# A change to a kernel

A Trainium2 kernel in raw Bass. Each change is traced through the code before it is run; then its result is given, and at the end why.

## The kernel

This version passes the check below. Parts that the changes do not touch are left out, as marked.

~~~python
from contextlib import ExitStack
import numpy as np
import concourse.bass as bass
from concourse import mybir
ALU = mybir.AluOpType
ACT = mybir.ActivationFunctionType
AXX = mybir.AxisListType.X
F32 = mybir.dt.float32
I32 = mybir.dt.int32
I16 = mybir.dt.int16
P = 128
FEATURES = 128
EDGE_FEATURES = 64
TILES = 8
EDGES = TILES * P
HALF = TILES // 2
CHUNK = 512
QUARTERS = CHUNK // P
LEAD = P - EDGE_FEATURES
WINDOW = LEAD + P
STEP = P
TABLES = 4
EPS = 1e-5
LAYERS = 3
GROUPS = [range(q, min(q + 3, TILES)) for q in range(0, TILES, 3)]
ZEROS = 1536
EARLY = 4
RING = 4
def sizes(nodes, edges):
# ... lines 30 to 37 stand in the diff
    ROWW = FEATURES + 1
    TROWS = NP + P
    p_table = nc.dram_tensor("p_table", [NP, FEATURES], F32, kind="Internal").ap()
    g_tables = [nc.dram_tensor(f"g_table{k}", [NP, FEATURES], F32, kind="Internal").ap() for k in range(2)]
    assert NP < 1 << 15
    index16 = nc.dram_tensor("index16", [SUPERS, 2, EDGES], I16, kind="Internal").ap()
    x1_rows = nc.dram_tensor("x1_rows", [NP, FEATURES], F32, kind="Internal").ap()
    dinv_row = nc.dram_tensor("dinv_row", [1, NP], F32, kind="Internal").ap()
    sums = [nc.dram_tensor(f"sums{k}", [TROWS, ROWW], F32, kind="Internal").ap() for k in range(TABLES)]
    whole = ExitStack()
    with whole:
        def sb(name, shape, dt=F32):
            return whole.enter_context(nc.sbuf_tensor(name, shape, dt))
        sem = lambda name: whole.enter_context(nc.semaphore(name))
        carrier = sem("carrier")
        acc = sb("acc", [P, NP])
        dinv = sb("dinv", [P, NP])
# ... lines 55 to 57 left out
        iota_w = sb("iota_w", [P, WINDOW])
# ... lines 59 to 74 left out
        lin1b_r = sb("lin1b_r", [P, FEATURES])
        cols = sb("cols", [P, 2 + 5 * LAYERS])
        bn_s = sb("bn_s", [P, LAYERS])
        bn_b = sb("bn_b", [P, LAYERS])
        bn_t = sb("bn_t", [P, LAYERS])
        bn_d = sb("bn_d", [P, LAYERS])
        first_i = sb("first_i", [1, SUPERS], I32)
# ... lines 82 to 98 stand in the diff
    squares = [(t["w1b"], ins["W1b"]),
               (t["w2x"], ins["W2a"][0:FEATURES, :]), (t["w2g"], ins["W2a"][FEATURES:, :]),
               (t["w2b"], ins["W2b"]), (t["lin0"], ins["lin0_w"]), (t["lin1"], ins["lin1_w"])]
    REST = 16 * (len(squares) + len(rows) + 3)
    SUPERS = index16.shape[0]
    rounds = [(n, min(P, SUPERS - n)) for n in range(0, SUPERS, P)]
    flat = TROWS * (FEATURES + 1) // P
    pieces = [(table, at, min(ZEROS, flat - at)) for table in sums for at in range(0, flat, ZEROS)]
    with ExitStack() as ctx:
        def sb(name, shape, dt=F32):
            return ctx.enter_context(nc.sbuf_tensor(name, shape, dt))
        xc, pr = sb("xc", [P, 2, CHUNK]), sb("pr", [P, 2, QUARTERS, FEATURES])
        whole_index, short_index = sb("whole_index", [P, 2, EDGES], I32), sb("short_index", [P, 2, EDGES], I16)
# ... lines 112 to 119 stand in the diff
        x_in = [sem(f"x_in{b}") for b in range(2)]
        stored = [sem(f"p_stored{b}") for b in range(2)]
        index_in, shortened, index_stored = sem("whole_index_in"), sem("shortened"), sem("index_stored")
        dst_in, steps, reduced = sem("dst_all_in"), sem("wide_steps"), sem("wide_reduced")
        zeroed, cleared = sem("zeroed"), sem("cleared")
        made, multiplied, biased = sem("made"), sem("multiplied"), sem("biased")
        bn, turned, copied, joined = sem("bn"), sem("w_turned"), sem("w_copied"), sem("w_joined")
        turned_w = sb("turned_w", [P, 2, FEATURES])
        ps_w = ctx.enter_context(nc.psum_tensor("ps_w", [P, 2, FEATURES], F32))
        block = ctx.enter_context(nc.Block())
        @block.sync
        def _(sp):
            sp.dma_start(w1x[:, :], ins["W1a"][0:FEATURES, :]).then_inc(weights_in, 16)
            sp.dma_start(b1a_r[:, :], ins["b1a"].rearrange("(a n) -> a n", a=1).to_broadcast([P, FEATURES])).then_inc(weights_in, 16)
            for b in range(2):
                sp.sem_inc(stored[b], 16)
            with sp.Fori(0, NCHUNK // 2) as i:
                for b in range(2):
                    c = i * 2 + b
                    sp.wait_ge(multiplied, c + 1)
                    sp.dma_start(xc[:, b, :], ins["xT"][:, bass.ds(c * CHUNK, CHUNK)]).then_inc(x_in[b], 16)
        @block.gpsimd
        def _(pool):
            nc.gpsimd.memset(ident[:, :], 0.0).then_inc(made, 1)
            nc.gpsimd.memset(triangle[:, :], 1.0).then_inc(made, 1)
            nc.gpsimd.memset(ones[:, :], 1.0)
            nc.gpsimd.memset(t["eps"][:, :], EPS)
            pool.wait_ge(made, 2)
            nc.gpsimd.affine_select(out=ident[:, :], in_=ident[:, :], compare_op=ALU.not_equal, fill=1.0, base=0,
                                    pattern=[[-1, P]], channel_multiplier=1).then_inc(made, 1)
            nc.gpsimd.affine_select(out=triangle[:, :], in_=triangle[:, :], compare_op=ALU.is_ge, fill=0.0, base=0,
                                    pattern=[[-1, P]], channel_multiplier=1).then_inc(made, 1)
            nc.gpsimd.iota(t["iota_w"][:, :], pattern=[[1, WINDOW]], base=0, channel_multiplier=0,
                           allow_small_or_imprecise_dtypes=True).then_inc(made, 1)
            for j, offset in enumerate((-EDGE_FEATURES, LEAD, 0)):
                nc.gpsimd.iota(t["part_node"][:, j:j + 1], pattern=[[0, 1]], base=offset, channel_multiplier=1,
                               allow_small_or_imprecise_dtypes=True).then_inc(made, 1)
            nc.gpsimd.iota(t["starts"][:, :], pattern=[[STEP, NP // STEP]], base=0, channel_multiplier=0,
# ... lines 158 to 164 stand in the diff
                if j > EARLY:
                    pool.wait_ge(multiplied, 2 + (j - EARLY) * NCHUNK // (len(pieces) - EARLY))
                pool.dma_start(table.rearrange("(p a) c -> p (a c)", p=P)[:, at:at + width], dinv[:, 0:width]).then_inc(zeroed, 16)
            pool.wait_ge(steps, 6)
            nc.gpsimd.partition_all_reduce(most[:, :], beyond[:, :], P, bass.bass_isa.ReduceOp.max).then_inc(reduced, 1)
            pool.wait_ge(zeroed, 16 * len(pieces))
        @block.tensor
        def _(pe):
            pe.sem_inc(multiplied, 2)
            pe.wait_ge(weights_in, 32)
            with pe.Fori(0, NCHUNK // 2) as i:
                for b in range(2):
# ... lines 177 to 179 left out
                    for q in range(QUARTERS):
                        last = nc.tensor.matmul(ps[b][:, q, :], xc[:, b, q * P:(q + 1) * P], w1x[:, :], start=True, stop=True)
                    last.then_inc(multiplied, 1)
# ... lines 183 to 186 left out
            for j in range(2):
                last = nc.tensor.matmul(ps_w[:, j, :], turned_w[:, j, :], t["w2g"][:, :], start=True, stop=True)
            last.then_inc(joined, 1)
        @block.vector
        def _(dve):
            nc.vector.memset(dinv[:, 0:ZEROS], 0.0).then_inc(cleared, 1)
            dve.sem_inc(biased, 2)
            dve.wait_ge(dst_in, 32)
            nc.vector.tensor_tensor(place[:, :, :], dst_c[:, :, :], t["first"][:, :].unsqueeze(2).to_broadcast([P, SUPERS, TILES]),
                                    ALU.subtract).then_inc(steps, 1)
            dve.wait_ge(steps, 1)
            places = place[:, :, :].rearrange("p n t -> p (n t)")
            nc.vector.tensor_reduce(ends[:, 0:1], places, AXX, ALU.min).then_inc(steps, 1)
            nc.vector.tensor_reduce(ends[:, 1:2], places, AXX, ALU.max).then_inc(steps, 1)
            dve.wait_ge(steps, 3)
            nc.vector.tensor_scalar(ends[:, 2:3], ends[:, 0:1], -1.0, None, ALU.mult).then_inc(steps, 1)
# ... lines 203 to 214 stand in the diff
                    dve.wait_ge(index_stored, 16 * j)
                nc.vector.tensor_scalar(short_index[0:count, :, :], whole_index[0:count, :, :], 0.0, None, ALU.add).then_inc(shortened, 1)
            nc.vector.memset(dinv[:, ZEROS:], 0.0)
            conv_b, gamma, beta, mean, var = (t["cols"][:, 2 + LAYERS * j:2 + LAYERS * (j + 1)] for j in range(5))
            dve.wait_ge(bn, 1)
            nc.vector.reciprocal(t["bn_d"][:, :], t["bn_t"][:, :]).then_inc(bn, 1)
            dve.wait_ge(bn, 2)
            nc.vector.tensor_tensor(t["bn_s"][:, :], t["bn_d"][:, :], gamma, ALU.mult).then_inc(bn, 1)
            nc.vector.tensor_tensor(t["bn_t"][:, :], conv_b, mean, ALU.subtract).then_inc(bn, 1)
            dve.wait_ge(bn, 4)
            nc.vector.tensor_tensor(t["bn_d"][:, :], t["bn_t"][:, :], t["bn_s"][:, :], ALU.mult).then_inc(bn, 1)
            dve.wait_ge(bn, 5)
            nc.vector.tensor_tensor(t["bn_b"][:, :], t["bn_d"][:, :], beta, ALU.add)
            dve.wait_ge(weights_in, 32)
            with dve.Fori(0, NCHUNK // 2) as i:
                for b in range(2):
                    c = i * 2 + b
                    dve.wait_ge(multiplied, c + 3)
                    dve.wait_ge(stored[b], (i + 1) * 16)
                    nc.vector.tensor_tensor(pr[:, b, :, :], ps[b][:, :, :],
                                            b1a_r[:, :].unsqueeze(1).to_broadcast([P, QUARTERS, FEATURES]),
# ... lines 236 to 241 stand in the diff
            act.dma_start(t["first"][:, :], ins["first"].to_broadcast([P, SUPERS])).then_inc(dst_in, 16)
            act.dma_start(t["cols"][:, :], ins["cols"]).then_inc(rest_in, 16)
            for j, (n, count) in enumerate(rounds):
                if j > 0:
                    act.wait_ge(shortened, j)
                for part, name in enumerate(("src_flat", "dst_flat")):
                    act.dma_start(whole_index[0:count, part, :], ins[name].rearrange("a (n e) -> (a n) e", e=EDGES)[n:n + count, :]).then_inc(index_in, 16)
                act.wait_ge(shortened, j + 1)
                act.dma_start(index16[n:n + count, :, :], short_index[0:count, :, :]).then_inc(index_stored, 16)
            for tile, source in squares:
                act.dma_start(tile[:, :], source).then_inc(rest_in, 16)
            for tile, name in rows:
                act.dma_start(tile[:, :], ins[name].rearrange("(a n) -> a n", a=1).to_broadcast([P, FEATURES])).then_inc(rest_in, 16)
# ... lines 255 to 261 stand in the diff
                for b in range(2):
                    c = i * 2 + b
                    act.wait_ge(biased, c + 3)
                    act.dma_start(p_table[bass.ds(c * CHUNK, CHUNK), :].rearrange("(q p) n -> p q n", p=P),
                                  pr[:, b, :, :]).then_inc(stored[b], 16)
            act.wait_ge(turned, 1)
            nc.scalar.activation(turned_w[:, :, :], ps_w[:, :, :], ACT.Copy).then_inc(copied, 1)
# ... lines 269 to 271 left out
            for b in range(2):
                act.wait_ge(stored[b], 16 * (NCHUNK // 2 + 1))
            act.wait_ge(index_stored, 16 * len(rounds))
def each_way(eng, t, program):
    flag = eng.value_load(t["wide"][0:1, 0:1], min_val=0, max_val=1)
    with eng.If(flag):
        program(True)
    with eng.Else():
        program(False)
def visits(eng, wide, n, slot, windows, carrier):
    if not wide:
        yield n, slot, None
        return
    eng.sem_inc(carrier, 1)
    with eng.Fori(0, windows // 2) as v:
        for s in range(2):
            yield n * windows + v * 2 + s, s, v * 2 + s
def message_pass(nc, t, ins, p_table, index16, sums, SUPERS):
    dinv, ident, ones = t["dinv"], t["ident"], t["ones"]
    NP = dinv.shape[1]
    WINDOWS = NP // STEP
    carrier = t["carrier"]
    with ExitStack() as ctx:
        def sb(name, shape, dt=F32):
            return ctx.enter_context(nc.sbuf_tensor(name, shape, dt))
        index_b = sb("index_b", [P, 2, 2, EDGES], I16)
        src_c = sb("src_c", [P, 2, TILES], I32)
        mixed = sb("mixed", [P, 2, EDGES])
        mixed_w = sb("mixed_w", [P, 2, FEATURES])
        pick = sb("pick", [P, 2, EDGES])
# ... lines 302 to 307 left out
        same = sb("same", [P, 2, TILES, P])
        rank = sb("rank", [P, TILES])
        source = sb("source", [P, TILES])
        offset = sb("offset", [P, TILES])
        moved = sb("moved", [P, TILES])
        rows = sb("rows", [P, 2, TILES, FEATURES + 1])
        total = sb("total", [P, 2, TILES, FEATURES + 1])
        target = sb("target", [P, 2, TILES], I32)
        ps_rows = [ctx.enter_context(nc.psum_tensor(f"ps_rows{h}", [P, HALF, FEATURES], F32)) for h in range(2)]
        ps_total = [ctx.enter_context(nc.psum_tensor(f"ps_total{g}", [P, len(group), FEATURES + 1], F32)) for g, group in enumerate(GROUPS)]
        ps_degree = ctx.enter_context(nc.psum_tensor("ps_degree", [P, WINDOW], F32))
        sem = lambda name: ctx.enter_context(nc.semaphore(name))
# ... lines 320 to 325 left out
        same_ready, marked_ready, steps = sem("same_ready"), sem("marked_ready"), sem("steps")
# ... lines 327 to 329 left out
        added = [sem(f"added{k}") for k in range(TABLES)]
# ... lines 331 to 333 left out
        def _(sp):
            def program(wide):
                with sp.Fori(0, SUPERS // 2) as i:
                    for b in range(2):
                        n = i * 2 + b
                        sp.wait_ge(index_free, n + 1)
                        sp.dma_start(index_b[:, b, :, :], index16[bass.ds(n, 1), :, :].to_broadcast([P, 2, EDGES])).then_inc(index_in[b], 16)
                        sp.dma_start(src_c[:, b, :], ins["src_cols"][:, bass.ds(n * TILES, TILES)]).then_inc(index_in[b], 16)
                        sp.wait_ge(attr_free, n + 1)
                        sp.dma_start(mixed[0:EDGE_FEATURES, b, :], ins["attrT"][:, bass.ds(n * EDGES, EDGES)]).then_inc(attr_in[b], 16)
                        for m, s, w in visits(sp, wide, n, b, WINDOWS, carrier):
                            base = w * STEP if wide else sp.value_load(t["first_i"][0:1, bass.ds(n, 1)], min_val=0, max_val=NP - WINDOW)
                            sp.wait_ge(visited, m * 2 + 2)
                            if not wide:
                                sp.dma_start(mixed_w[lead, s, :], p_table[bass.ds(base, LEAD), :]).then_inc(window_in[s], 16)
                            sp.dma_start(window[:, s, :], p_table[bass.ds(base if wide else base + LEAD, P), :]).then_inc(window_in[s], 16)
# ... lines 350 to 353 left out
        def _(dve):
            def pick_out(wide, n, m, s, b, w):
                if wide:
                    nc.vector.tensor_scalar(nodes_w[:, s, 1:2], t["part_node"][:, 2:3], t["starts"][:, bass.ds(w, 1)], None, ALU.add).then_inc(nodes_ready, 1)
                else:
                    nc.vector.tensor_scalar(nodes_w[:, s, :], t["part_node"][:, 0:2], t["first"][:, bass.ds(n, 1)], None, ALU.add).then_inc(nodes_ready, 1)
                dve.wait_ge(nodes_ready, m + 1)
                dve.wait_ge(visited, m * 2 + 2)
                if not wide:
                    nc.vector.tensor_scalar(mixed[lead, s, :], index_b[lead, b, 1, :], nodes_w[lead, s, 0:1], 0.0, ALU.is_equal, ALU.add,
                                            accum_out=degree_c[lead, s, 0:1]).then_inc(picks_ready, 1)
                nc.vector.tensor_scalar(pick[:, s, :], index_b[:, b, 1, :], nodes_w[:, s, 1:2], 0.0, ALU.is_equal, ALU.add,
                                        accum_out=degree_c[:, s, 1:2]).then_inc(picks_ready, 1)
# ... lines 367 to 371 left out
            def compare_sources(n, b):
# ... lines 373 to 375 left out
                for q in range(TILES):
                    last = nc.vector.scalar_tensor_tensor(out=same[:, b, q, :], in0=index_b[:, b, 0, q * P:(q + 1) * P], scalar=source[:, q:q + 1],
# ... lines 378 to 391 left out
            def program(wide):
                with dve.Fori(0, SUPERS // 2) as i:
                    for b in range(2):
                        n = i * 2 + b
                        dve.wait_ge(index_in[b], (i + 1) * 32)
                        if not wide:
                            pick_out(wide, n, n, b, b, None)
                            spread_degrees(wide, n, b)
                        else:
                            dve.wait_ge(attr_free, n + 1)
                        compare_sources(n, b)
                        find_targets(n, b)
                        for m, s, w in visits(dve, wide, n, b, WINDOWS, carrier):
                            if wide:
                                pick_out(wide, n, m, s, b, w)
                                spread_degrees(wide, m, s)
                                add_degrees(wide, m, w * STEP)
                        dve.wait_ge(target_ready, n + 1)
                        dve.sem_inc(index_free, 1)
                        if not wide:
                            add_degrees(wide, n, dve.value_load(t["first_i"][0:1, bass.ds(n, 1)], min_val=0, max_val=NP - WINDOW))
# ... lines 413 to 416 left out
        def _(pe):
            def edges_of(h, q):
                return slice((h * HALF + q) * P, (h * HALF + q + 1) * P)
            def from_both(h, b):
                for q in range(HALF):
                    e = edges_of(h, q)
                    nc.tensor.matmul(ps_rows[h][:, q, :], mixed[:, b, e], mixed_w[:, b, :], start=True, stop=False)
                    last = nc.tensor.matmul(ps_rows[h][:, q, :], pick[:, b, e], window[:, b, :], start=False, stop=True)
# ... lines 425 to 429 left out
            def from_window(h, s):
                for q in range(HALF):
                    last = nc.tensor.matmul(ps_rows[h][:, q, :], pick[:, s, edges_of(h, q)], window[:, s, :],
# ... lines 433 to 440 left out
            def program(wide):
                with pe.Fori(0, SUPERS // 2) as i:
                    for b in range(2):
                        n = i * 2 + b
                        pe.wait_ge(attr_in[b], (i + 1) * 16)
                        if wide:
                            for h in range(2):
                                pe.wait_ge(rows_ready, n * 2 + h + 1)
                                from_attributes(h, b)
                        for m, s, w in visits(pe, wide, n, b, WINDOWS, carrier):
                            pe.wait_ge(window_in[s], (n * (WINDOWS // 2) + (w - s) // 2) * 16 + 16 if wide else i * 32 + 32)
                            pe.wait_ge(picks_ready, m + 1 if wide else m * 2 + 2)
                            for h in range(2):
                                if wide:
                                    from_window(h, s)
                                else:
                                    pe.wait_ge(rows_ready, n * 2 + h + 1)
                                    from_both(h, b)
                                if h == 0:
                                    sum_degrees(wide, m, s)
                        pe.wait_ge(same_ready, n + 1)
                        for g, group in enumerate(GROUPS):
                            pe.wait_ge(rows_ready, n * 2 + group[-1] // HALF + 3)
                            pe.wait_ge(total_ready, n * len(GROUPS) + g + 1)
                            for q in group:
                                last = nc.tensor.matmul(ps_total[g][:, q - group[0], :], same[:, b, q, :], rows[:, b, q, :], start=True, stop=True)
                            last.then_inc(total_done, 1)
                        pe.wait_ge(total_done, (n + 1) * len(GROUPS))
                        pe.sem_inc(attr_free, 1)
# ... lines 470 to 475 left out
        def _(act):
            def program(wide):
                with act.Fori(0, SUPERS // 2) as i:
                    for b in range(2):
                        n = i * 2 + b
                        for h in range(2):
                            last = (n + 1) * WINDOWS - 1 if wide else n
                            act.wait_ge(visited, last * 2 + CREDIT + h + 1)
                            nc.scalar.activation(rows[:, b, h * HALF:(h + 1) * HALF, 0:FEATURES], ps_rows[h][:, :, :], ACT.Relu).then_inc(rows_ready, 1)
                        act.wait_ge(total_free, n + 1)
                        for g, group in enumerate(GROUPS):
                            act.wait_ge(total_done, n * len(GROUPS) + g + 1)
                            nc.scalar.activation(total[:, b, group[0]:group[-1] + 1, :], ps_total[g][:, :, :], ACT.Copy).then_inc(total_ready, 1)
# ... lines 489 to 512 left out
def degree_roots(nc, degree, row):
    with ExitStack() as ctx:
        spread = ctx.enter_context(nc.sbuf_tensor("spread", [P, degree.shape[1] // P], F32))
# ... lines 516 to 550 left out
def update_nodes(nc, t, ins, sums, dinv_row, x1_rows, g_table, NCHUNK):
    ident, dinv, acc = t["ident"], t["dinv"], t["acc"]
    b2a, lin0_b = t["cols"][:, 0:1], t["cols"][:, 1:2]
    spread = [P, QUARTERS, FEATURES]
    carrier = t["carrier"]
    with ExitStack() as ctx:
        def sb(name, shape, dt=F32):
            return ctx.enter_context(nc.sbuf_tensor(name, shape, dt))
# ... lines 559 to 569 left out
        pa, pb, po, pt, pl, pc, pd = (ctx.enter_context(nc.psum_tensor(x, spread, F32)) for x in ("pa", "pb", "po", "pt", "pl", "pc", "pd"))
        flat = lambda ps: ps[:, :, :].rearrange("p q n -> p (q n)")
        sem = lambda name: ctx.enter_context(nc.semaphore(name))
# ... lines 573 to 663 left out
        def _(pe):
            def step(k, live):
                if live(1):
                    c, b, _ = live(1)
                    pe.wait_ge(diagonals, c * 2 + 2)
                    for q in range(QUARTERS):
                        last = nc.tensor.matmul(pa[:, q, :], total[:, b, q, 0:FEATURES], scale_d[:, b, q, :], start=True, stop=True)
# ... lines 671 to 688 left out
                if live(2):
# ... lines 690 to 692 left out
                    for q in range(QUARTERS):
                        last = nc.tensor.transpose(pt[:, q, :], x1[:, b, q, :], ident[:, :])
                    last.then_inc(turned, 1)
                if live(1):
# ... lines 697 to 699 left out
                    for q in range(QUARTERS):
                        last = nc.tensor.matmul(po[:, q, :], mid_c[:, q * P:(q + 1) * P], t["w2b"][:, :], start=True, stop=True)
                    last.then_inc(outed, 1)
            pipeline(pe, NCHUNK, 4, step)
        @block.scalar
        def _(act):
            def step(k, live):
# ... lines 707 to 730 left out
                if live(3):
                    c, b, used = live(3)
                    act.wait_ge(projected, c + 1)
                    nc.scalar.activation(acc[:, bass.ds(c * CHUNK, CHUNK)], flat(pd), ACT.Copy).then_inc(acc_ready, 1)
                    act.wait_ge(g_stored[b], used * 16 + 16)
                    nc.scalar.activation(g_rows[:, b, :, :], pc[:, :, :], ACT.Copy).then_inc(g_ready, 1)
                if live(2):
# ... lines 738 to 741 left out
                    act.dma_start(x1_rows[bass.ds(c * CHUNK, CHUNK), :].rearrange("(q p) n -> p q n", p=P),
                                  x1[:, b, :, :]).then_inc(x1_stored[b], 16)
                if live(3):
                    c, b, _ = live(3)
                    act.wait_ge(g_ready, c + 2)
                    act.dma_start(g_table[bass.ds(c * CHUNK, CHUNK), :].rearrange("(q p) n -> p q n", p=P),
# ... lines 748 to 754 left out
            pipeline(act, NCHUNK, 4, step)
            for b in range(2):
                act.wait_ge(x1_stored[b], NCHUNK // 2 * 16 + 16)
                act.wait_ge(g_stored[b], NCHUNK // 2 * 16 + 16)
# ... lines 759 to 767 left out
        nc.vector.bn_aggr(moments[:, q, :], stats[:, q, :]).then_inc(mom, 1)
    dve.wait_ge(mom, c * QUARTERS + QUARTERS)
def project_chunk(nc, weights, hs_c, ps_rows, ps_cols):
    for q in range(QUARTERS):
        nc.tensor.matmul(ps_rows[:, q, :], hs_c[:, q * P:(q + 1) * P], weights, start=True, stop=True)
    return nc.tensor.matmul(ps_cols, weights, hs_c, start=True, stop=True)
def convolve_semaphores(sem):
# ... lines 775 to 785 stand in the diff
            return ctx.enter_context(nc.sbuf_tensor(f"{name}{layer}", shape, dt))
        src_c, dst_c = sb("gsrc", [P, RING, TILES], I32), sb("gdst", [P, 2, TILES], I32)
        place = sb("place", [P, 2, TILES])
        pick = sb("gpick", [P, 2, TILES, WINDOW])
        rows = sb("grows", [P, RING, TILES, FEATURES])
        ps = [ctx.enter_context(nc.psum_tensor(f"gps{layer}_{b}", [P, WINDOW], F32)) for b in range(2)]
        src_in, dst_in, rows_in = sems["src_in"], sems["dst_in"], sems["rows_in"]
        dst_free, rows_used, placed, picked, added, summed, issued = (
            sems[x] for x in "dst_free rows_used placed picked acc_added summed gathers_issued".split())
        done = layer * SUPERS
        if layer + 1 < LAYERS:
            chunk_end = project_steps(nc, t, ctx, sb, g_next, layer, layer * NCHUNK, chunk_sems)
# ... lines 798 to 833 stand in the diff
                for r in range(RING):
                    n = i * RING + r + done
                    at = bass.ds((i * RING + r) * TILES, TILES)
                    sp.wait_ge(rows_used, n + 1)
                    sp.dma_start(src_c[:, r, :], ins["src_cols"][:, at]).then_inc(src_in[r], 16)
                    sp.wait_ge(dst_free, n + 1)
                    sp.dma_start(dst_c[:, r % 2, :], ins["dst_cols"][:, at]).then_inc(dst_in[r % 2], 16)
        @block.gpsimd
        def _(pool):
            with pool.Fori(0, SUPERS // RING) as i:
                for r in range(RING):
                    pool.wait_ge(src_in[r], (i + done // RING + 1) * 16)
                    pool.sem_inc(issued, 1)
                    for q in range(TILES):
                        pool.indirect_dma_start(rows[:, r, q, :], None, g_table,
                                                bass.IndirectOffsetOnAxis(ap=src_c[:, r, q:q + 1], axis=0)).then_inc(rows_in[r], 16)
        @block.vector
        def _(dve):
            def pick_out(local, m, s, b, w):
                dve.wait_ge(summed, m + 1)
                start, span = (t["first"][:, bass.ds(local, 1)], WINDOW) if w is None else (t["starts"][:, bass.ds(w, 1)], STEP)
                nc.vector.tensor_tensor(place[:, s, :], dst_c[:, b, :], start.to_broadcast([P, TILES]), ALU.subtract).then_inc(placed, 1)
                dve.wait_ge(placed, m + 1)
                for q in range(TILES):
                    last = nc.vector.tensor_scalar(pick[:, s, q, 0:span], t["iota_w"][:, 0:span], place[:, s, q:q + 1], None, ALU.is_equal)
                last.then_inc(picked, 1)
            def add_sums(m, s, base, span):
# ... lines 861 to 909 stand in the diff
            with act.Fori(0, NCHUNK) as c:
                chunk_end["scalar"](act, c)
            chunk_end["stores"](act)
def project_semaphores(sem):
    return {x: sem(x + "_p") for x in "scaled h_ready hs_ready projected g_ready acc_ready g_stored".split()}
def project_steps(nc, t, ctx, sb, g_table, layer, done, sems):
    acc, dinv = t["acc"], t["dinv"]
    spread = [P, QUARTERS, FEATURES]
    t_c, h_c, hs_c, g_rows = sb("t_c", [P, CHUNK]), sb("h_c", [P, CHUNK]), sb("hs_c", [P, CHUNK]), sb("g_rows", spread)
    pr = ctx.enter_context(nc.psum_tensor(f"pr{layer}", spread, F32))
    pc = ctx.enter_context(nc.psum_tensor(f"pc{layer}", [P, CHUNK], F32))
    scaled, h_ready, hs_ready, projected, g_ready, acc_ready, g_stored = (
        sems[x] for x in "scaled h_ready hs_ready projected g_ready acc_ready g_stored".split())
    def vector(dve, c):
        at, n = bass.ds(c * CHUNK, CHUNK), c + done
        nc.vector.tensor_tensor(t_c[:, :], acc[:, at], dinv[:, at], ALU.mult).then_inc(scaled, 1)
        dve.wait_ge(h_ready, n + 1)
        nc.vector.tensor_tensor(hs_c[:, :], h_c[:, :], dinv[:, at], ALU.mult).then_inc(hs_ready, 1)
        dve.wait_ge(projected, n + 1)
        nc.vector.tensor_scalar(acc[:, at], pc[:, :], 0.0, None, ALU.add).then_inc(acc_ready, 1)
    def tensor(pe, c):
        n = c + done
# ... lines 932 to 934 left out
        project_chunk(nc, t["conv"][:, layer + 1, :], hs_c[:, :], pr, pc[:, :]).then_inc(projected, 1)
    def scalar(act, c):
        n = c + done
        act.wait_ge(scaled, n + 1)
        nc.scalar.activation(h_c[:, :], t_c[:, :], ACT.Relu, bias=t["bn_b"][:, layer:layer + 1],
                             scale=t["bn_s"][:, layer:layer + 1]).then_inc(h_ready, 1)
# ... lines 941 to 944 left out
        act.dma_start(g_table[bass.ds(c * CHUNK, CHUNK), :].rearrange("(q p) n -> p q n", p=P), g_rows[:, :, :]).then_inc(g_stored, 16)
    def start(act):
        if layer == 0:
# ... lines 948 to 950 left out
    def stores(act):
        act.wait_ge(g_stored, (done + acc.shape[1] // CHUNK + 1) * 16)
    return {"vector": vector, "tensor": tensor, "scalar": scalar, "stores": stores, "start": start}
def finish_steps(nc, t, ctx, sb, x1_rows, out):
    acc, dinv = t["acc"], t["dinv"]
    spread = [P, QUARTERS, FEATURES]
    layer = LAYERS - 1
    t_c, h_c = sb("t_c", [P, CHUNK]), sb("h_c", [P, CHUNK])
    x1, x1_bias, res, y = sb("x1", spread), sb("x1_bias", spread), sb("res", spread), sb("y", spread)
    stats, moments, dev, inv, shift = norm_tiles(sb)
    ps = ctx.enter_context(nc.psum_tensor("ps_f", spread, F32))
    x1_in, stored, scaled, h_ready, biased, lined, res_ready, stat, stat_seen, mom, dev_ready, inv_ready, shift_ready, y_ready = (
        ctx.enter_context(nc.semaphore(f"{x}_f")) for x in
        "x1_in stored scaled h_ready biased lined res_ready stat stat_seen mom dev_ready inv_ready shift_ready y_ready".split())
    def vector(dve, c):
        at = bass.ds(c * CHUNK, CHUNK)
        nc.vector.tensor_tensor(t_c[:, :], acc[:, at], dinv[:, at], ALU.mult).then_inc(scaled, 1)
        dve.wait_ge(x1_in, c * 16 + 16)
        nc.vector.tensor_tensor(x1_bias[:, :, :], x1[:, :, :], t["lin1b_r"][:, :].unsqueeze(1).to_broadcast(spread), ALU.add).then_inc(biased, 1)
# ... lines 970 to 972 left out
        nc.vector.tensor_tensor(res[:, :, :], ps[:, :, :], x1_bias[:, :, :], ALU.add).then_inc(res_ready, 1)
# ... lines 974 to 978 left out
        nc.vector.scalar_tensor_tensor(out=shift[:, :], in0=moments[:, :, 0], scalar=-1.0, in1=inv[:, :],
                                       op0=ALU.mult, op1=ALU.mult).then_inc(shift_ready, 1)
        dve.wait_ge(shift_ready, c + 1)
        dve.sem_inc(stat_seen, 1)
    def tensor(pe, c):
        pe.wait_ge(h_ready, c + 1)
        for q in range(QUARTERS):
            last = nc.tensor.matmul(ps[:, q, :], h_c[:, q * P:(q + 1) * P], t["lin1"][:, :], start=True, stop=True)
        last.then_inc(lined, 1)
    def scalar(act, c):
        act.dma_start(x1[:, :, :], x1_rows[bass.ds(c * CHUNK, CHUNK), :].rearrange("(q p) n -> p q n", p=P)).then_inc(x1_in, 16)
        act.wait_ge(scaled, c + 1)
        nc.scalar.activation(h_c[:, :], t_c[:, :], ACT.Relu, bias=t["bn_b"][:, layer:layer + 1],
                             scale=t["bn_s"][:, layer:layer + 1]).then_inc(h_ready, 1)
# ... lines 993 to 1008 left out
def kernel(**inputs):
# ... lines 1010 to 1012 left out
    nodes, edges = a["x"].shape[0], a["src"].shape[0]
    NP, SUPERS = sizes(nodes, edges)
    EP = SUPERS * EDGES
    def padded(v, rows, fill=0):
# ... lines 1017 to 1030 left out
    ins = {k[3:]: nc.dram_tensor(k, v.shape, mybir.dt.from_np(v.dtype), kind="ExternalInput").ap() for k, v in arrays.items()}
# ... lines 1032 to 1035 left out
~~~

## The check

Each version is built for the chip and then run in the instruction-level simulator with its race detector on. The run must end, and the outputs must be finite and agree with the reference within bounds. A version can fail by a data race, a semaphore race, a deadlock, NaN or inf, wrong values, a read of memory that it has not written, or a refusal by the build. The simulator fills memory that was never written with NaN and refuses most reads of bytes that still belong to an earlier tile.

## Change 1, to the kernel above

~~~diff
--- before.py
+++ after.py
@@ -30,8 +30,6 @@
     chunks = -(-(nodes + 1 + WINDOW) // CHUNK)
     supers = -(-edges // EDGES)
     return (chunks + chunks % 2) * CHUNK, supers + -supers % RING
-def supers_of_chunk(nodes, edges):
-    return -(-CHUNK * edges // (nodes * EDGES * RING)) * RING
 def build(nc, nodes, edges, ins, out):
     NP, SUPERS = sizes(nodes, edges)
     NCHUNK = NP // CHUNK
@@ -82,17 +80,18 @@
         first = sb("first", [P, SUPERS], I32)
         starts = sb("starts", [P, NP // STEP])
         wide = sb("wide", [P, 1], I32)
-        uneven = sb("uneven", [P, 1], I32)
-        PACE = supers_of_chunk(nodes, edges)
-        setup(nc, locals(), ins, p_table, index16, sums, NP, NCHUNK, TROWS, PACE)
+        ends_at = sb("ends_at", [P, SUPERS // 2], I32)
+        chunk_at = sb("chunk_at", [P, SUPERS // 2], I32)
+        late = sb("late", [P, NCHUNK], I32)
+        setup(nc, locals(), ins, p_table, index16, sums, NP, NCHUNK, TROWS)
         message_pass(nc, locals(), ins, p_table, index16, sums, SUPERS)
         degree_roots(nc, dinv, dinv_row)
         update_nodes(nc, locals(), ins, sums, dinv_row, x1_rows, g_tables[0], NCHUNK)
         convolve_sems, project_sems = convolve_semaphores(sem), project_semaphores(sem)
         for layer in range(LAYERS):
-            convolve(nc, locals(), ins, g_tables[layer % 2], g_tables[(layer + 1) % 2], x1_rows, out, SUPERS, NCHUNK, PACE, layer,
+            convolve(nc, locals(), ins, g_tables[layer % 2], g_tables[(layer + 1) % 2], x1_rows, out, SUPERS, NCHUNK, layer,
                      convolve_sems, project_sems)
-def setup(nc, t, ins, p_table, index16, sums, NP, NCHUNK, TROWS, PACE):
+def setup(nc, t, ins, p_table, index16, sums, NP, NCHUNK, TROWS):
     dinv, ident, ones, triangle = t["dinv"], t["ident"], t["ones"], t["triangle"]
     w1x, b1a_r = t["w1x"], t["b1a_r"]
     rows = [(t["b1b_r"], "b1b"), (t["b2b_r"], "b2b"), (t["lin1b_r"], "lin1_b")]
@@ -112,8 +111,12 @@
         dst_c, place = sb("dst_all", [P, SUPERS, TILES], I32), sb("place_all", [P, SUPERS, TILES])
         ends = sb("ends", [P, 4])
         beyond, most = sb("beyond", [P, 1]), sb("most", [P, 1])
-        paced = sb("paced", [P, -(-SUPERS // PACE), PACE])
-        behind, lag = sb("behind", [P, SUPERS]), sb("lag", [P, 1])
+        PAIRS = SUPERS // 2
+        chunk_no, chunk_end = sb("chunk_no", [P, NCHUNK]), sb("chunk_end", [P, NCHUNK])
+        passed = sb("passed", [P, PAIRS - 1, NCHUNK])
+        full = sb("full", [P, PAIRS + 1])
+        more, drop = sb("more", [P, PAIRS]), sb("drop", [P, SUPERS - 1])
+        worst, good, early = sb("worst", [P, 2]), sb("good", [P, 2]), sb("early", [P, 1])
         ps = [ctx.enter_context(nc.psum_tensor(f"ps{b}", [P, QUARTERS, FEATURES], F32)) for b in range(2)]
         sem = lambda name: ctx.enter_context(nc.semaphore(name))
         weights_in, rest_in = sem("weights_in"), sem("rest_in")
@@ -158,7 +161,9 @@
                            allow_small_or_imprecise_dtypes=True).then_inc(made, 1)
             nc.gpsimd.iota(t["spare"][:, :], pattern=[[0, 1]], base=NP, channel_multiplier=1,
                            allow_small_or_imprecise_dtypes=True).then_inc(made, 1)
-            nc.gpsimd.iota(paced[:, :, :], pattern=[[CHUNK, -(-SUPERS // PACE)], [0, PACE]], base=-CHUNK, channel_multiplier=0,
+            nc.gpsimd.iota(chunk_no[:, :], pattern=[[1, NCHUNK]], base=0, channel_multiplier=0,
+                           allow_small_or_imprecise_dtypes=True).then_inc(made, 1)
+            nc.gpsimd.iota(chunk_end[:, :], pattern=[[CHUNK, NCHUNK]], base=CHUNK, channel_multiplier=0,
                            allow_small_or_imprecise_dtypes=True).then_inc(made, 1)
             pool.wait_ge(cleared, 1)
             for j, (table, at, width) in enumerate(pieces):
@@ -203,12 +208,22 @@
             nc.vector.tensor_scalar(ends[:, 3:4], ends[:, 1:2], float(WINDOW - 1), None, ALU.subtract).then_inc(steps, 1)
             dve.wait_ge(steps, 5)
             nc.vector.tensor_tensor(beyond[:, :], ends[:, 2:3], ends[:, 3:4], ALU.max).then_inc(steps, 1)
-            dve.wait_ge(made, 11)
-            nc.vector.tensor_tensor(behind[:, :], paced[:, :, :].rearrange("p a b -> p (a b)")[:, 0:SUPERS], t["first"][:, :], ALU.subtract).then_inc(steps, 1)
-            dve.wait_ge(steps, 7)
-            nc.vector.tensor_reduce(lag[:, :], behind[:, :], AXX, ALU.max).then_inc(steps, 1)
+            dve.wait_ge(made, 12)
+            pair_first = t["first"][:, :].rearrange("p (n two) -> p n two", two=2)[:, 1:, 0]
+            nc.vector.tensor_tensor(passed[:, :, :], pair_first.unsqueeze(2).to_broadcast([P, PAIRS - 1, NCHUNK]),
+                                    chunk_end[:, :].unsqueeze(1).to_broadcast([P, PAIRS - 1, NCHUNK]), ALU.is_ge).then_inc(steps, 1)
+            nc.vector.memset(full[:, 0:1], 0.0)
+            nc.vector.tensor_tensor(drop[:, :], t["first"][:, 0:SUPERS - 1], t["first"][:, 1:], ALU.subtract).then_inc(steps, 1)
             dve.wait_ge(steps, 8)
-            nc.vector.tensor_scalar(t["uneven"][:, :], lag[:, :], 0.0, None, ALU.is_gt)
+            nc.vector.tensor_reduce(full[:, 1:PAIRS], passed[:, :, :], AXX, ALU.add).then_inc(steps, 1)
+            nc.vector.tensor_reduce(worst[:, 0:1], drop[:, :], AXX, ALU.max).then_inc(steps, 1)
+            dve.wait_ge(steps, 10)
+            nc.vector.tensor_scalar(full[:, PAIRS:], full[:, PAIRS - 1:PAIRS], 0.0, None, ALU.add).then_inc(steps, 1)
+            dve.wait_ge(steps, 11)
+            nc.vector.tensor_tensor(more[:, :], full[:, 1:], full[:, 0:PAIRS], ALU.subtract).then_inc(steps, 1)
+            nc.vector.tensor_scalar(t["chunk_at"][:, :], full[:, 0:PAIRS], 0.0, None, ALU.add)
+            dve.wait_ge(steps, 12)
+            nc.vector.tensor_reduce(worst[:, 1:2], more[:, :], AXX, ALU.max).then_inc(steps, 1)
             for j, (_, count) in enumerate(rounds):
                 dve.wait_ge(index_in, 32 * j + 32)
                 if j > 0:
@@ -236,6 +251,19 @@
                                             ALU.add).then_inc(biased, 1)
             dve.wait_ge(reduced, 1)
             nc.vector.tensor_scalar(t["wide"][:, :], most[:, :], 0.0, None, ALU.is_gt)
+            dve.wait_ge(steps, 13)
+            nc.vector.tensor_scalar(good[:, 0:1], most[:, :], 0.0, None, ALU.is_le).then_inc(steps, 1)
+            nc.vector.tensor_scalar(good[:, 1:2], worst[:, 1:2], 1.0, None, ALU.is_le).then_inc(steps, 1)
+            dve.wait_ge(steps, 15)
+            nc.vector.scalar_tensor_tensor(out=early[:, :], in0=worst[:, 0:1], scalar=0.0, in1=good[:, 0:1],
+                                           op0=ALU.is_le, op1=ALU.mult).then_inc(steps, 1)
+            dve.wait_ge(steps, 16)
+            nc.vector.tensor_tensor(early[:, :], early[:, :], good[:, 1:2], ALU.mult).then_inc(steps, 1)
+            dve.wait_ge(steps, 17)
+            nc.vector.tensor_scalar(t["ends_at"][:, :], more[:, :], early[:, 0:1], None, ALU.mult)
+            nc.vector.tensor_tensor(worst[:, 0:1], full[:, PAIRS:], early[:, :], ALU.mult).then_inc(steps, 1)
+            dve.wait_ge(steps, 18)
+            nc.vector.tensor_scalar(t["late"][:, :], chunk_no[:, :], worst[:, 0:1], None, ALU.is_ge)
         @block.scalar
         def _(act):
             act.dma_start(dst_c[:, :, :].rearrange("p n t -> p (n t)"), ins["dst_cols"]).then_inc(dst_in, 16)
@@ -255,7 +283,7 @@
             act.dma_start(t["conv"][:, :, :], ins["conv_w"].rearrange("l k n -> k l n")).then_inc(rest_in, 16)
             act.dma_start(t["first_i"][:, :], ins["first"]).then_inc(rest_in, 16)
             act.wait_ge(rest_in, REST)
-            act.wait_ge(made, 10)
+            act.wait_ge(made, 12)
             nc.scalar.activation(t["bn_t"][:, :], t["cols"][:, 2 + 4 * LAYERS:2 + 5 * LAYERS], ACT.Sqrt,
                                  bias=t["eps"][:, 0:1]).then_inc(bn, 1)
             with act.Fori(0, NCHUNK // 2) as i:
@@ -775,11 +803,10 @@
     one = "dst_free rows_used placed picked acc_added summed gathers_issued"
     return {**{x: sem(x) for x in one.split()}, "src_in": [sem(f"src_in{r}") for r in range(RING)],
             "dst_in": [sem(f"dst_in{b}") for b in range(2)], "rows_in": [sem(f"rows_in{r}") for r in range(RING)]}
-def convolve(nc, t, ins, g_table, g_next, x1_rows, out, SUPERS, NCHUNK, PACE, layer, sems, chunk_sems):
+def convolve(nc, t, ins, g_table, g_next, x1_rows, out, SUPERS, NCHUNK, layer, sems, chunk_sems):
     acc = t["acc"]
     NP = acc.shape[1]
     WINDOWS = NP // STEP
-    WHOLE = SUPERS // PACE
     carrier = t["carrier"]
     with ExitStack() as ctx:
         def sb(name, shape, dt=F32):
@@ -798,36 +825,17 @@
         else:
             chunk_end = finish_steps(nc, t, ctx, sb, x1_rows, out)
         block = ctx.enter_context(nc.Block())
-        def in_turn(eng, way, ring, end):
-            if way == "even":
-                for j in range(PACE // RING):
-                    ring(j)
-                with eng.Fori(0, WHOLE - 1) as c:
-                    for j in range(PACE // RING):
-                        ring((c + 1) * (PACE // RING) + j)
+        def in_turn(eng, wide, super_tile, end):
+            with eng.Fori(0, SUPERS // RING) as i:
+                for r in range(RING):
+                    super_tile(i, r)
+                    if r % 2 == 1 and not wide:
+                        pair = i * (RING // 2) + r // 2
+                        with eng.If(eng.value_load(t["ends_at"][0:1, bass.ds(pair, 1)], min_val=0, max_val=1)):
+                            end(eng.value_load(t["chunk_at"][0:1, bass.ds(pair, 1)], min_val=0, max_val=NCHUNK - 1))
+            with eng.Fori(0, NCHUNK) as c:
+                with eng.If(eng.value_load(t["late"][0:1, bass.ds(c, 1)], min_val=0, max_val=1)):
                     end(c)
-                for i in range(WHOLE * PACE // RING, SUPERS // RING):
-                    ring(i)
-                with eng.Fori(WHOLE - 1, NCHUNK) as c:
-                    end(c)
-            else:
-                with eng.Fori(0, SUPERS // RING) as i:
-                    ring(i)
-                with eng.Fori(0, NCHUNK) as c:
-                    end(c)
-        def each_of_three(eng, program):
-            flag = eng.value_load(t["wide"][0:1, 0:1], min_val=0, max_val=1)
-            with eng.If(flag):
-                program("wide")
-            with eng.Else():
-                if WHOLE < 2:
-                    program("narrow")
-                else:
-                    flag = eng.value_load(t["uneven"][0:1, 0:1], min_val=0, max_val=1)
-                    with eng.If(flag):
-                        program("narrow")
-                    with eng.Else():
-                        program("even")
         @block.sync
         def _(sp):
             with sp.Fori(0, SUPERS // RING) as i:
@@ -861,49 +869,44 @@
                 dve.wait_ge(summed, m + 3)
                 dve.wait_ge(added, m + 2)
                 nc.vector.tensor_tensor(acc[:, bass.ds(base, span)], acc[:, bass.ds(base, span)], ps[s][:, 0:span], ALU.add).then_inc(added, 1)
-            def program(way):
-                wide = way == "wide"
-                def ring(i):
-                    for r in range(RING):
-                        local, b = i * RING + r, r % 2
-                        n = local + done
-                        dve.wait_ge(dst_in[b], (i * (RING // 2) + done // 2 + r // 2 + 1) * 16)
-                        for m, s, w in visits(dve, wide, n, b, WINDOWS, carrier):
-                            pick_out(local, m, s, b, w)
-                            if wide:
-                                add_sums(m, s, w * STEP, STEP)
-                        dve.sem_inc(dst_free, 1)
-                        if not wide:
-                            add_sums(n, b, dve.value_load(t["first_i"][0:1, bass.ds(local, 1)], min_val=0, max_val=NP - WINDOW), WINDOW)
-                in_turn(dve, way, ring, lambda c: chunk_end["vector"](dve, c))
+            def program(wide):
+                def super_tile(i, r):
+                    local, b = i * RING + r, r % 2
+                    n = local + done
+                    dve.wait_ge(dst_in[b], (i * (RING // 2) + done // 2 + r // 2 + 1) * 16)
+                    for m, s, w in visits(dve, wide, n, b, WINDOWS, carrier):
+                        pick_out(local, m, s, b, w)
+                        if wide:
+                            add_sums(m, s, w * STEP, STEP)
+                    dve.sem_inc(dst_free, 1)
+                    if not wide:
+                        add_sums(n, b, dve.value_load(t["first_i"][0:1, bass.ds(local, 1)], min_val=0, max_val=NP - WINDOW), WINDOW)
+                in_turn(dve, wide, super_tile, lambda c: chunk_end["vector"](dve, c))
             if layer == 0:
                 dve.sem_inc(dst_free, 2)
-            each_of_three(dve, program)
+            each_way(dve, t, program)
         @block.tensor
         def _(pe):
-            def program(way):
-                wide = way == "wide"
+            def program(wide):
                 span = STEP if wide else WINDOW
-                def ring(i):
-                    for r in range(RING):
-                        local, b = i * RING + r, r % 2
-                        n = local + done
-                        pe.wait_ge(rows_in[r], (i + done // RING + 1) * 16 * TILES)
-                        for m, s, w in visits(pe, wide, n, b, WINDOWS, carrier):
-                            pe.wait_ge(picked, m + 1)
-                            pe.wait_ge(added, m + 1)
-                            for q in range(TILES):
-                                last = nc.tensor.matmul(ps[s][:, 0:span], rows[:, r, q, :], pick[:, s, q, 0:span], start=(q == 0), stop=(q == TILES - 1))
-                            last.then_inc(summed, 1)
-                        last_visit = (n + 1) * WINDOWS - 1 if wide else n
-                        pe.wait_ge(summed, last_visit + 3)
-                        pe.sem_inc(rows_used, 1)
-                in_turn(pe, way, ring, lambda c: chunk_end["tensor"](pe, c))
+                def super_tile(i, r):
+                    n, b = i * RING + r + done, r % 2
+                    pe.wait_ge(rows_in[r], (i + done // RING + 1) * 16 * TILES)
+                    for m, s, w in visits(pe, wide, n, b, WINDOWS, carrier):
+                        pe.wait_ge(picked, m + 1)
+                        pe.wait_ge(added, m + 1)
+                        for q in range(TILES):
+                            last = nc.tensor.matmul(ps[s][:, 0:span], rows[:, r, q, :], pick[:, s, q, 0:span], start=(q == 0), stop=(q == TILES - 1))
+                        last.then_inc(summed, 1)
+                    last_visit = (n + 1) * WINDOWS - 1 if wide else n
+                    pe.wait_ge(summed, last_visit + 3)
+                    pe.sem_inc(rows_used, 1)
+                in_turn(pe, wide, super_tile, lambda c: chunk_end["tensor"](pe, c))
             if layer == 0:
                 pe.sem_inc(summed, 2)
                 pe.sem_inc(rows_used, RING)
                 pe.sem_inc(added, 2)
-            each_of_three(pe, program)
+            each_way(pe, t, program)
         @block.scalar
         def _(act):
             chunk_end["start"](act)
~~~

### Trace

1. Hunks in order.
 - `supers_of_chunk` is removed.
 - In `build`, `uneven` and `PACE` go. `ends_at`, `chunk_at` [P, SUPERS//2] and `late` [P, NCHUNK] (I32) come, and the signatures lose `PACE`.
 - In setup, `paced`, `behind` and `lag` go. `chunk_no`, `chunk_end`, `passed`, `full`, `more`, `drop`, `worst`, `good` and `early` come.
 - Pool: one iota becomes two on `made`.
 - DVE: `steps` grows from 8 to 18, in two places.
 - ACT: `made` wait goes from 10 to 12.
 - `convolve`: `in_turn` now ends a chunk after an odd super tile under `ends_at`, and finishes the rest under `late`. The DVE and PE programs are rewritten as `super_tile` and chosen with `each_way`.

2. Count of `made`. Two memsets give 2, two affine_selects 4, `iota_w` 5, three `part_node` 8, `starts` 9, `spare` 10, `chunk_no` 11, `chunk_end` 12. `dve.wait_ge(made, 12)` and the ACT wait of 12 can both be met. Pool needs `cleared` only after these iotas, and DVE gives it first. This closes.

3. Count of `steps`. The old part ends at 6 with `beyond`. Then `passed` is 7, `drop` 8, the reduce into `full[:, 1:PAIRS]` 9, `worst[:, 0:1]` 10, `full[:, PAIRS:]` 11, `more` 12, `worst[:, 1:2]` 13, the two `good` columns 14 and 15, `early` 16 and 17, the second `worst[:, 0:1]` 18. Each reader waits for its producer: 8 before the reduces, 10 before the copy of the last `full`, 11 before `more`, 12 before its reduce, 13, 15, 16, 17 and 18 likewise. Pool's `wait_ge(steps, 6)` still means `beyond`.

4. Is `full[:, 0:1]` ordered, having no increment? Its memset precedes `drop` on the DVE, and the strict FIFO engine finishes it before the increment to 8, which is waited for. `chunk_at`, `ends_at` and `late` are read only in later blocks. `chunk_no` is covered by `made` 12.

5. Operands. `pair_first` has shape [P, PAIRS-1] with step 2, broadcast over NCHUNK; `chunk_end` is broadcast the other way; both match `passed`. `early[:, 0:1]` and `worst[:, 0:1]` are F32 [P,1] scalars in SBUF, legal for the DVE. The new tiles start at partition 0, so no two inputs differ in quadrant. `passed` takes (PAIRS-1)*NCHUNK*4 bytes; SUPERS is not given, so no total can be formed.

6. Logic of the table. `full[j]` counts the chunks with end <= first[2j], for j from 1 to PAIRS-1; `full[0]` = 0 and `full[PAIRS]` repeats the last. After pair j the chunk `full[j]` is ended when `more[j]` is 1. Example with first = 0, 100, 200, 300, 420, 500, 560, 640 (four pairs): `full` = 0, 0, 0, 1, 1, `more` = 0, 0, 1, 0. Chunk 0 ends after pair 2 (super tiles 4 and 5). Super tile 6 begins at 560 >= 512, so no later window touches chunk 0, given `drop` <= 0. `late` is c >= 1, so the remaining chunks run once each, in order. With `early` = 0, `ends_at` is zero and `late` is 1 everywhere. The last pair never ends a chunk. The semantics are right; a jump over two chunks makes `worst[:, 1:2]` 2 and turns `early` off.

7. Bounds: `chunk_at` is loaded only under a set flag. There `full[j]` is below `full[j+1]`, and first is at most NP-WINDOW by the declared bound of `first_i`, so it is at most NCHUNK-1 minus one. Fine.

8. Can engines stall? DVE and PE read the same flags, hence take chunk ends at the same super tiles. ACT runs `Fori(0, NCHUNK)` in chunk order and both others also end chunks 0, 1, 2 and so on. DVE in `vector` waits for `h_ready` (ACT, fed by `scaled`) and `projected` (PE, fed by `hs_ready`). PE arrives after the pair's matmuls, whose `picked` increments DVE has already issued. Nothing circular is found.

9. Does the chunk end see a completed `acc`? The tail of `super_tile` for narrow is `add_sums(n, b, ...)`, whose last line is `nc.vector.tensor_tensor(acc[:, bass.ds(base, span)], ...).then_inc(added, 1)`. When r is odd, next on the DVE come value_load of `ends_at`, the branch, value_load of `chunk_at`, and then `nc.vector.tensor_tensor(t_c[:, :], acc[:, at], dinv[:, at], ALU.mult)`. Neither `in_turn` nor `vector` waits for `added` in between.

10. Do the bytes overlap? In the example super tile 5 has base 500 and span 192, so it writes acc columns 500 to 691. Chunk 0 is columns 0 to 511. Columns 500 to 511 are written by the add and read by the very next DVE datapath instruction. A chunk is now ended exactly at the pair that straddles its boundary, so an overlap is the normal case. It is missing only where first[2j+1] is already at or past the chunk end.

11. Could something else order it? `add_sums` waits `added` at m+2 before its own add. With the preload of 2 this covers the earlier adds, not this one. PE's `wait_ge(added, m + 1)` orders PE, not DVE. The value loads read `ends_at` and `chunk_at`; they signal nothing about the add. The Trainium skill's VectorE page says that the DRAIN does not make a same-engine read-after-write safe, that a following op can see a stale tail, and that a semaphore or one intervening DVE op removes it. The printed lines hold neither a wait nor an intervening DVE compute op. The kernel elsewhere waits for exactly this, as with `dve.wait_ge(placed, m + 1)` after the write of `place`.

12. How did the removed ordering differ? The old `even` path ran group c+1 entirely before `end(c)`, a chunk's delay, so the last add was generally well past chunk c. At the end, `end` began with an early chunk, and `dve.wait_ge(h_ready, n + 1)` inside it ordered the last add before a later chunk's read: `scaled` is raised after the add on the FIFO engine. The delay carried the ordering, and the change takes it away. This does not settle every input of the old version, but it explains why the missing wait need not have shown.

13. The other direction: `vector` writes `acc[:, at]` for the next layer and the next add is at base >= chunk end, so no overlap. `finish_steps` opens with the same unguarded read of `acc`, so the hazard is present in all three layers. In `project_steps` PE's chunk matmuls go to `pr` and `pc`, separate tensors from `ps`; no fault there.

14. Weighing. Setup arithmetic, counts and chunk choice hold. The fault met first is the unguarded read of `acc` by the chunk end directly after the add that writes the same columns. It needs `early` = 1 and a straddling super tile, both ordinary for sorted narrow edges. An input that is wide or jumps chunks would hide it. The forecast is a data race on `acc`; a remaining chance of passing comes from unknown graph shapes.

Verdict before the run: it fails with a data race (chance of passing: 25 in 100).

### Result

The version failed with a data race.

~~~text
RaceCondition: Single-core race (core 0)
READ(acc) without proper synchronization with prior op WRITE(acc) which is DVE instruction #4455, but this READ is only synchronized with DVE instructions through #4454.
Prior Instruction I-3440 : DVE TensorTensor out=[dt.float32@acc_set:R[DVE_tmp_3443][[13312, 128], [1, 192]]] in=[dt.float32@acc_set:R[DVE_tmp_3443][[13312, 128], [1, 192]], dt.float32@gps0_1_set:[[192, 128], [1, 192]]] op=AluOpType.add  update:S[acc_added]++1
Current Instruction I-3471 : DVE TensorTensor out=[dt.float32@t_c0_set:[[512, 128], [1, 512]]] in=[dt.float32@acc_set:R[DVE_tmp_3476][[13312, 128], [1, 512]], dt.float32@dinv_set:R[DVE_tmp_3478][[13312, 128], [1, 512]]] op=AluOpType.mult  update:S[scaled_p]++1
~~~

## Trying a fix

Steps 9 to 11 found it: I-3440, DVE #4455, is the 192-column add through `gps0_1`; I-3471 is the 512-column read into `t_c0`, synchronized only through #4454. A wait for `added` at `m + 3` inside `add_sums` also covers the `late` loop and the wide path.

~~~diff
--- before.py
+++ after.py
@@ -870,4 +870,5 @@
                 dve.wait_ge(added, m + 2)
                 nc.vector.tensor_tensor(acc[:, bass.ds(base, span)], acc[:, bass.ds(base, span)], ps[s][:, 0:span], ALU.add).then_inc(added, 1)
+                dve.wait_ge(added, m + 3)
             def program(wide):
                 def super_tile(i, r):
~~~

PE preloads `added` with 2 and each visit adds 1, so the add of visit `m` brings it to `m + 3`, across layers too. The wait needs only that add and its predecessors, so it cannot close a cycle, and it takes no space. Every chunk end then follows completed adds, in all three layers. The remaining risk is a second fault, in the conditional chunk ends or their left-out waits, that this race hid; passing is likely. Chance of passing: 86 in 100.

The patched version passed the check.

The pass confirms that the wait at `m + 3` clears the race on the checked input; the patched version was not run on a chip. The wait cures the fault under `ends_at` and in the `late` loop, and it keeps the chunk ends of the change. The wide path had no such fault: its last add writes the last `STEP` columns, `late` begins there with chunk 0, and `h_ready` orders the later chunks. It orders more than is needed: after an even super tile, and between wide visits, no chunk end follows, yet the next `pick_out` must now wait for the add.

## Why change 1 failed

Program order on the DVE does not complete a write before the next instruction reads it; the message applies this rule and the Trainium skill's VectorE page states it. A wait protects the read only if it covers the last add, by its own count or through an increment raised after that add, as `h_ready` does for a later chunk.

The older kernel had the same unguarded read. In the loop of its `even` path `end(c)` ran after the whole group c+1, so with evenly spread edges the last add lay past chunk c; that is spacing by data, not a wait.

Harm on a chip is unclear: the page measured stale scalars and a stale tail just behind the writer. Here the read may reach the shared columns hundreds of elements later (not run).

The trace in hindsight. The forecast of a data race on `acc` was right, and steps 9 to 11 decided it. Step 10's numbers hold: 500 + 192 - 1 = 691, sharing columns 500 to 511 with chunk 0. The other counts also hold: `made` 12, `steps` 18, `full` = 0, 0, 0, 1, 1.

Step 10 goes too far in calling the overlap the normal case: the chunk's end lies above first[2j] and at or below first[2j+2], and the last add misses the chunk when first[2j+1] is at or past that end. Step 12's claim that `end` began with an early chunk is not shown for the `even` path: there `eng.Fori(WHOLE - 1, NCHUNK)` begins with chunk WHOLE - 1, and of the two narrow paths only `narrow` begins with chunk 0. Its "generally well past chunk c" is a guess about the spacing of the old groups, and that delay only kept the bytes apart; it ordered nothing. Step 14 is too narrow in saying that the fault needs a straddling super tile: in step 6's example the last add, columns 640 to 831, lies wholly in chunk 1, with which `late` begins.

The message does not say whether the chunk was ended under `ends_at` or in the `late` loop. Step 13's claim for all three layers rests on the code, since the message shows layer 0; the patched version has its wait in the shared `add_sums`, which covers each layer.

To carry over. When a change moves a consumer directly behind the producer of the same bytes on VectorE, check for a wait that covers that very last write, by its own count or through a later increment, since earlier spacing may have hidden that none existed.
